# A change to a kernel

A Trainium2 kernel in Tile. Each change is traced through the code before it is run; then its result is given, and at the end why.

## The inputs

The reference program's inputs, by name, type and shape:

~~~text
L0_attn_x: float32 [2, 4096, 256]
L0_attn_sin: float32 [1024, 16]
L0_attn_cos: float32 [1024, 16]
L0_attn_decay: float32 [16, 2, 1]
L0_attn_Wq: float32 [256, 256]
L0_attn_Wv: float32 [256, 256]
L0_attn_Wo: float32 [256, 256]
L0_attn_Wg: float32 [256, 256]
L0_attn_ln_g: float32 [256]
L0_attn_ln_b: float32 [256]
L0_ffn_gate_W: float32 [256, 8]
L0_ffn_W1: float32 [8, 256, 512]
L0_ffn_b1: float32 [8, 512]
L0_ffn_W2: float32 [8, 512, 256]
L0_ffn_b2: float32 [8, 256]
~~~

## The kernel

This version passes the check below.

~~~python
from contextlib import ExitStack
import concourse.bass as bass
import concourse.tile as tile
from concourse import mybir
from concourse.bass import ds, ts
from concourse.masks import make_identity
from concourse._compat import with_exitstack
FP = mybir.dt.float32
I32 = mybir.dt.int32
AF = mybir.ActivationFunctionType
ALU = mybir.AluOpType
AX = mybir.AxisListType
P = 128
TB = 512
NT = TB // P
SL = 256
EPS = 1e-5
FEW = 5
FIRST = 3
LAG = 1
ENG = mybir.EngineType
IN_ORDER = {ENG.PE, ENG.DVE, ENG.Activation, ENG.SP}
SYNC = mybir.DependencyInfo(mybir.DependencyClass.Sync, mybir.DependencyReason.DATA)
GROUPS = (12, 4)
@with_exitstack
def kernel_body(
    ctx: ExitStack,
    tc: tile.TileContext,
    x: bass.AP,
    decay: bass.AP,
    wqT: bass.AP,
    wvT: bass.AP,
    wgT: bass.AP,
    woT: bass.AP,
    ln_g: bass.AP,
    ln_b: bass.AP,
    gate_w: bass.AP,
    w1: bass.AP,
    b1: bass.AP,
    w2: bass.AP,
    b2: bass.AP,
    out: bass.AP,
):
    nc = tc.nc
    B, L, D = x.shape
    H = decay.shape[0]
    E, _, F = w1.shape
    NC = D // P
    NF = F // P
    NB = B * L // TB
    BPS = L // TB
    DH = D // H
    assert sum(GROUPS) == NB
    xb = x.rearrange("b (n t p) d -> (b n) p t d", t=NT, p=P)
    ob = out.rearrange("b (n t p) d -> (b n) p t d", t=NT, p=P)
    const = ctx.enter_context(tc.tile_pool(name="const", bufs=1))
    ctx.enter_context(tc.manual_schedule(engines=IN_ORDER))
    work = ctx.enter_context(tc.tile_pool(name="work", bufs=2))
    small = ctx.enter_context(tc.tile_pool(name="small", bufs=2))
    slot = ctx.enter_context(tc.tile_pool(name="slot", bufs=2))
    ROW = D + 8
    KEPT = NC * F + D + NF + 1
    dram = ctx.enter_context(tc.tile_pool(name="dram", bufs=1, space=bass.MemoryType.DRAM))
    ps_a = ctx.enter_context(tc.tile_pool(name="ps_a", bufs=3, space=bass.MemoryType.PSUM))
    ps_y = ctx.enter_context(tc.tile_pool(name="ps_y", bufs=2, space=bass.MemoryType.PSUM))
    ps_s = ctx.enter_context(tc.tile_pool(name="ps_s", bufs=3, space=bass.MemoryType.PSUM))
    lam_col = const.tile([P, NC], FP, tag="lam_col", name="lam_col")
    x_tiles = {}
    WIDE = 5
    wide_done = []
    def wide_tile(name):
        wide_done.append(False)
        t = work.tile([P, NT, D], FP, tag="x", name=name, bufs=WIDE)
        return t, len(wide_done) - 1
    def wide_is_free():
        return wide_done[-WIDE]
    def load_x(i):
        t, k = wide_tile(f"x_{i}")
        nc.sync.dma_start(out=t, in_=xb[i])
        x_tiles[i] = t, k
    def load_square(name, w):
        t = const.tile([P, NC, D], FP, tag=name, name=name)
        nc.sync.dma_start(out=t, in_=w.rearrange("(c p) o -> p c o", p=P))
        return t
    load_x(0)
    lam_row = const.tile([1, H], FP, tag="lam_row", name="lam_row")
    nc.sync.dma_start(out=lam_row, in_=decay[:, 1, :].rearrange("h x -> x h"))
    wv_sb = load_square("wv_sb", wvT)
    wg_sb = load_square("wg_sb", wgT)
    wq_sb = load_square("wq_sb", wqT)
    lng_sb = const.tile([P, NC], FP, tag="lng", name="lng_sb")
    nc.sync.dma_start(out=lng_sb, in_=ln_g)
    lnb_sb = const.tile([P, NC], FP, tag="lnb", name="lnb_sb")
    nc.sync.dma_start(out=lnb_sb, in_=ln_b)
    wo_sb = load_square("wo_sb", woT)
    gw_sb = const.tile([P, NC, E], FP, tag="gw", name="gw_sb")
    nc.sync.dma_start(out=gw_sb, in_=gate_w.rearrange("(c p) e -> p c e", p=P))
    ident = const.tile([P, P], FP, tag="ident", name="ident")
    make_identity(nc, ident)
    ones = const.tile([P, P], FP, tag="ones", name="ones")
    nc.vector.memset(ones, 1.0)
    tri = const.tile([P, P], FP, tag="tri", name="tri")
    nc.gpsimd.memset(tri, 0.0)
    nc.gpsimd.affine_select(
        out=tri, in_=tri, compare_op=ALU.is_gt, fill=-1.0, base=0,
        pattern=[[1, P]], channel_multiplier=-1,
    )
    lam_ch = const.tile([1, H, DH], FP, tag="lam_ch", name="lam_ch")
    nc.vector.tensor_copy(lam_ch, lam_row.unsqueeze(2).broadcast_to([1, H, DH]))
    eps_sb = const.tile([P, 1], FP, tag="eps", name="eps_sb")
    nc.vector.memset(eps_sb, EPS)
    half_neg = const.tile([P, NT, 1], FP, tag="half_neg", name="half_neg")
    nc.vector.memset(half_neg, -0.5)
    rank_sb = const.tile([P, NT, E], FP, tag="rank", name="rank_sb")
    for e in range(E):
        nc.vector.memset(rank_sb[:, :, e : e + 1], float(E - e))
    within = const.tile([P, E, NT + 1], FP, tag="within", name="within")
    nc.vector.memset(within, 1.0)
    nc.vector.memset(within[:, :, 0:1], 0.0)
    takes = []
    for k in range(2):
        takes.append(const.tile([P, E, NT + 1], FP, tag=f"take_{k}", name=f"take_{k}"))
        nc.vector.memset(takes[k][:, :, NT:], 0.0)
    load_x(1)
    load_x(2)
    kept = const.tile([P, E, KEPT], FP, tag="kept", name="kept")
    w2_sb = const.tile([P, E, NF, D], FP, tag="w2_sb", name="w2_sb")
    for e in range(E):
        nc.vector.memset(kept[:, e, KEPT - 1 :], float(E - e))
    def keep(e, after):
        dma = nc.sync.dma_start(
            out=w2_sb[:, e, :, :], in_=w2[e].rearrange("(c p) d -> p c d", p=P)
        )
        if after is not None:
            tc.add_manual_dep(dma.ins, after, SYNC, reason="not all at once")
        at = 0
        for src, n in (
            (w1[e].rearrange("(c p) f -> p c f", p=P), NC),
            (b2[e : e + 1].partition_broadcast(P), 1),
            (b1[:, ts(e, NF)].unsqueeze(1), 1),
        ):
            size = n * src.shape[-1]
            nc.sync.dma_start(
                out=kept[:, e, at : at + size].rearrange("p (c f) -> p c f", c=n), in_=src
            )
            at += size
    MAXS = 21
    m_tab = const.tile([1, MAXS, E], FP, tag="m_tab", name="m_tab")
    nc.gpsimd.iota(m_tab, [[1, MAXS], [0, E]], base=0, channel_multiplier=0,
                   allow_small_or_imprecise_dtypes=True)
    row_tab = const.tile([1, 2, MAXS, E], FP, tag="row_tab", name="row_tab")
    nc.gpsimd.iota(row_tab[:, 1], [[0, MAXS], [1, E]], base=0, channel_multiplier=0,
                   allow_small_or_imprecise_dtypes=True)
    m_rows = const.tile([1, 4, E], FP, tag="m_rows", name="m_rows")
    nc.vector.tensor_scalar_mul(m_rows, m_tab[:, :4, :], float(SL))
    NONE = 2 * TB * max(GROUPS)
    zeros = const.tile([P, 1, D], FP, tag="zeros", name="zeros")
    nc.gpsimd.memset(zeros, 0.0)
    none = const.tile([P, 2 * E - 1, ROW - D], FP, tag="none", name="none")
    nc.gpsimd.iota(none, [[P, 2 * E - 1], [0, ROW - D]], base=NONE, channel_multiplier=1,
                   allow_small_or_imprecise_dtypes=True)
    nc.gpsimd.memset(none[:, :, 1:2], 0.0)
    def put_none(rows, k, n):
        rows = rows.rearrange("(n p) d -> p n d", p=P)
        return (
            nc.gpsimd.dma_start(out=rows[:, :, :D], in_=zeros.broadcast_to([P, n, D])),
            nc.gpsimd.dma_start(out=rows[:, :, D:], in_=none[:, k : k + n, :]),
        )
    no_rows = dram.tile([E * P, ROW], FP, tag="no_rows", name="no_rows")
    number = const.tile([P, NT, ROW - D], FP, tag="number", name="number")
    nc.gpsimd.iota(number, [[2 * P, NT], [0, ROW - D]], base=0, channel_multiplier=2,
                   allow_small_or_imprecise_dtypes=True)
    class Group:
        def __init__(self, k, n_blocks):
            self.k, self.n_blocks = k, n_blocks
            self.full = max(0, 4 * n_blocks - 7)
            self.rest = 8 * n_blocks + 7 - 2 * self.full
            assert self.rest <= MAXS
            self.cap = n_blocks * TB + P
            self.dump = E * self.cap
            rows = self.dump + (E - 1) * P
            self.xs = dram.tile([rows, ROW], FP, tag=f"xs_{k}", name=f"xs_{k}")
            self.ys = dram.tile(
                [NONE + (2 * E - 1) * P, D], FP, tag=f"ys_{k}", name=f"ys_{k}"
            )
            self.first = const.tile([P, E], FP, tag=f"first_{k}", name=f"first_{k}")
            nc.gpsimd.iota(self.first, [[self.cap, E]], base=0, channel_multiplier=0,
                           allow_small_or_imprecise_dtypes=True)
            self.base = self.first
            self.taken = const.tile([1, E], FP, tag=f"taken_{k}", name=f"taken_{k}")
            nc.vector.memset(self.taken, 0.0)
            self.filled = []
            self.stored = []
            self.dumps = const.tile([1, MAXS, 1], FP, tag=f"dumps_{k}", name=f"dumps_{k}")
            nc.vector.tensor_scalar(
                self.dumps, m_tab[:, :, 0:1], float(E - 1 - self.rest), 0.0, ALU.add, ALU.max
            )
            nc.vector.tensor_scalar(
                self.dumps, self.dumps, float(P), float(self.dump), ALU.mult, ALU.add
            )
            self.off = const.tile([1, MAXS, E], FP, tag=f"off_{k}", name=f"off_{k}")
            nc.vector.scalar_tensor_tensor(
                self.off, m_tab, float(P), self.dumps.broadcast_to([1, MAXS, E]),
                ALU.mult, ALU.subtract,
            )
        def put(self, dma, filled=None):
            key = f"xs_{self.k}"
            tc.declare_no_dep(dma.ins, group=key, reason="rows of their own")
            tc.add_to_no_dep_group(key, dma.ins)
            (self.filled if filled is None else filled).append(dma.ins.name)
        def put_none(self, row, e):
            self.put(nc.gpsimd.dma_start(out=self.xs[ds(row, P), :], in_=no_rows[ts(e, P), :]))
        def get(self, dma, writers):
            tc.add_to_no_dep_group(f"xs_{self.k}", dma.ins)
            for name in writers:
                tc.add_manual_dep(dma.ins, name, SYNC, reason="rows written before")
        def store(self, dma):
            key = f"ys_{self.k}"
            tc.declare_no_dep(dma.ins, group=key, reason="rows of their own")
            tc.add_to_no_dep_group(key, dma.ins)
            self.stored.append(dma.ins.name)
    groups = [Group(k, n) for k, n in enumerate(GROUPS)]
    def put_nones(after):
        for dma in put_none(no_rows, 0, E):
            tc.add_manual_dep(dma.ins, after, SYNC, reason="weights come first")
        for gr in groups:
            for dma in put_none(gr.xs[gr.dump :, :], E, E - 1):
                tc.add_manual_dep(dma.ins, after, SYNC, reason="weights come first")
                gr.put(dma)
    place = {}
    for gr in groups:
        for j in range(gr.n_blocks):
            place[len(place)] = (gr, j)
    def rstd_of(var, name, last=False):
        n = var.shape[1]
        r = small.tile([P, n, 1], FP, tag="rstd", name=f"rstd_{name}", bufs=6)
        if last:
            nc.scalar.activation(r, var, AF.Sqrt, bias=eps_sb)
            nc.vector.reciprocal(r, r)
            return r
        nc.vector.tensor_scalar_add(r, var, EPS)
        nc.gpsimd.tensor_tensor(r, r, half_neg[:, :n, :], ALU.pow)
        return r
    def row_stats(src, name):
        mv = small.tile([P, NT, 2], FP, tag="mv", name=f"mv_{name}")
        for t in range(NT):
            st = small.tile([P, 6], FP, tag="bnst", name=f"bnst_{name}_{t}", bufs=4)
            nc.vector.bn_stats(st, src(t))
            nc.vector.bn_aggr(mv[:, t, :], st)
        return mv
    def normalise(dst, src, mv, r, name):
        less = small.tile([P, 2, 1], FP, tag="less2", name=f"less_{name}")
        nc.vector.scalar_tensor_tensor(
            less, mv[:, 2:, 0:1], -1.0, r[:, 2:, :], ALU.mult, ALU.mult
        )
        for t in range(2):
            nc.vector.tensor_scalar(
                dst[:, t, :], src(t), mv[:, t, 0:1], r[:, t, :], ALU.subtract, ALU.mult
            )
        for t in range(2, NT):
            nc.scalar.activation(
                dst[:, t, :], src(t), AF.Identity, bias=less[:, t - 2, :], scale=r[:, t, :]
            )
    def columns_of(src, dst, name):
        for c in range(NC):
            pt = ps_a.tile([P, TB], FP, tag="pa", name=f"pt_{name}_{c}")
            for t in range(NT):
                nc.tensor.transpose(pt[:, ts(t, P)], src[:, t, ts(c, P)], ident)
            nc.scalar.copy(dst[:, c, :], pt)
    def project(w, xT, o, name):
        ps = ps_a.tile([P, TB], FP, tag="pa", name=name)
        for c in range(NC):
            last = nc.tensor.matmul(
                ps, w[:, c, ts(o, P)], xT[:, c, :], start=(c == 0), stop=(c == NC - 1)
            )
        projected[0] = last.ins.name
        return ps
    projected = [None]
    states = {}
    x1s = {}
    slots = []
    def attention(i):
        x_t, x_k = x_tiles.pop(i)
        xT = work.tile([P, NC, TB], FP, tag="xT", name=f"xT_{i}", bufs=1)
        columns_of(x_t, xT, f"x_{i}")
        yield
        state = work.tile([P, NC, TB], FP, tag="state", name=f"state_{i}")
        for o in range(NC):
            v_ps = project(wv_sb, xT, o, f"v_{i}_{o}")
            first = i % BPS == 0
            nc.vector.tensor_tensor_scan(
                state[:, o, :],
                lam_col[:, o : o + 1].broadcast_to([P, TB]),
                v_ps,
                0.0 if first else states[i - 1][:, o, TB - 1 : TB],
                ALU.mult,
                ALU.add,
            )
        states[i] = state
        yield
        gate = work.tile([P, NC, TB], FP, tag="gate", name=f"gate_{i}")
        for o in range(NC):
            g_ps = project(wg_sb, xT, o, f"g_{i}_{o}")
            nc.scalar.activation(gate[:, o, :], g_ps, AF.Tanh, scale=0.5)
            nc.vector.scalar_tensor_tensor(
                gate[:, o, :], gate[:, o, :], 1.0, g_ps, ALU.add, ALU.mult
            )
        yield
        y = work.tile([P, NC, TB], FP, tag="y", name=f"y_{i}", bufs=1)
        for o in range(NC):
            q_ps = project(wq_sb, xT, o, f"q_{i}_{o}")
            nc.vector.tensor_tensor(y[:, o, :], q_ps, state[:, o, :], ALU.mult)
        yield
        yn = work.tile([P, NT, D], FP, tag="y", name=f"yn_{i}", bufs=1)
        yt = []
        for t2 in range(NT // 2):
            pt = ps_y.tile([P, 2, D], FP, tag="py", name=f"yt_{i}_{t2}")
            for u in range(2):
                for c in range(NC):
                    nc.tensor.transpose(
                        pt[:, u, ts(c, P)], y[:, c, ts(2 * t2 + u, P)], ident
                    )
            yt.append(pt)
        mv = row_stats(lambda t: yt[t // 2][:, t % 2, :], f"y{i}")
        r = rstd_of(mv[:, :, 1:2], f"y{i}")
        yield
        normalise(yn, lambda t: yt[t // 2][:, t % 2, :], mv, r, f"y{i}")
        yield
        yg = work.tile([P, NC, TB], FP, tag="yg", name=f"yg_{i}", bufs=1)
        for c in range(NC):
            pt = ps_a.tile([P, TB], FP, tag="pa", name=f"yc_{i}_{c}")
            for t in range(NT):
                nc.tensor.transpose(pt[:, ts(t, P)], yn[:, t, ts(c, P)], ident)
            nc.scalar.activation(
                yg[:, c, :], pt, AF.Identity,
                bias=lnb_sb[:, c : c + 1], scale=lng_sb[:, c : c + 1],
            )
            nc.vector.tensor_tensor(yg[:, c, :], yg[:, c, :], gate[:, c, :], ALU.mult)
        yield
        rr = work.tile([P, NT, ROW], FP, tag="x1", name=f"x1_{i}", bufs=3)
        nc.vector.tensor_scalar_add(rr[:, :, D:], number, float(2 * TB * place[i][1]))
        for t2 in range(NT // 2):
            o_ps = ps_a.tile([P, 2, D], FP, tag="pa", name=f"ao_{i}_{t2}")
            for u in range(2):
                for c in range(NC):
                    nc.tensor.matmul(
                        o_ps[:, u, :], yg[:, c, ts(2 * t2 + u, P)], wo_sb[:, c, :],
                        start=(c == 0), stop=(c == NC - 1),
                    )
            nc.vector.tensor_tensor(
                rr[:, 2 * t2 : 2 * t2 + 2, :D], o_ps, x_t[:, 2 * t2 : 2 * t2 + 2, :], ALU.add
            )
        wide_done[x_k] = True
        x1 = rr
        mv = row_stats(lambda t: rr[:, t, :D], f"a{i}")
        r = rstd_of(mv[:, :, 1:2], f"a{i}")
        yield
        normalise(x1[:, :, :D], lambda t: rr[:, t, :D], mv, r, f"a{i}")
        x1s[i] = x1
        yield
        x1T = work.tile([P, NC, TB], FP, tag="x1T", name=f"x1T_{i}", bufs=1)
        columns_of(x1, x1T, f"x1_{i}")
        yield
        lg_ps = ps_y.tile([P, NT, E], FP, tag="py", name=f"lg_{i}")
        for t in range(NT):
            for c in range(NC):
                nc.tensor.matmul(
                    lg_ps[:, t, :], x1T[:, c, ts(t, P)], gw_sb[:, c, :],
                    start=(c == 0), stop=(c == NC - 1),
                )
        def stat(name):
            return small.tile([P, NT, 1], FP, tag=name, name=f"{name}_{i}")
        def row(name):
            return small.tile([P, NT, E], FP, tag=name, name=f"{name}_{i}")
        def wide(s):
            return s.broadcast_to([P, NT, E])
        m = stat("m")
        nc.vector.tensor_reduce(m, lg_ps, AX.X, ALU.max)
        less = small.tile([P, NT, E + 1], FP, tag="less_lg", name=f"less_lg_{i}")
        nc.vector.tensor_tensor(less[:, :, :E], lg_ps, wide(m), ALU.subtract)
        hot = small.tile([P, 2, NT, E], FP, tag="hot", name=f"hot_{i}")
        eq = row("eq")
        nc.vector.scalar_tensor_tensor(
            eq, less[:, :, :E], 0.0, rank_sb, ALU.is_equal, ALU.mult
        )
        first = x1[:, :, D + 1 : D + 2]
        nc.vector.tensor_reduce(first, eq, AX.X, ALU.max)
        nc.vector.tensor_tensor(hot[:, 0], eq, wide(first), ALU.is_equal)
        rest = row("rest")
        nc.vector.scalar_tensor_tensor(
            rest, hot[:, 0], -3.0e38, less[:, :, :E], ALU.mult, ALU.add
        )
        nc.vector.tensor_reduce(less[:, :, E:], rest, AX.X, ALU.max)
        g = small.tile([P, NT, E + 1], FP, tag="g", name=f"g_{i}")
        nc.scalar.activation(g, less, AF.Exp)
        eq2 = row("eq2")
        nc.vector.tensor_tensor(eq2, rest, wide(less[:, :, E:]), ALU.is_equal)
        nc.vector.tensor_tensor(eq2, eq2, rank_sb, ALU.mult)
        best = stat("best")
        nc.vector.tensor_reduce(best, eq2, AX.X, ALU.max)
        nc.vector.tensor_tensor(hot[:, 1], eq2, wide(best), ALU.is_equal)
        gr, j = place[i]
        taken = takes[i % 2]
        nc.vector.tensor_tensor(
            taken[:, :, :NT].rearrange("p e t -> p t e"), hot[:, 0], hot[:, 1], ALU.add
        )
        upto = small.tile([P, E * (NT + 1)], FP, tag="upto", name=f"upto_{i}")
        nc.vector.tensor_tensor_scan(
            upto, within.rearrange("p e t -> p (e t)"), taken.rearrange("p e t -> p (e t)"),
            0.0, ALU.mult, ALU.add,
        )
        den = stat("den")
        nc.vector.tensor_reduce(den, g[:, :, :E], AX.X, ALU.add)
        nc.vector.scalar_tensor_tensor(den, den, 1e-8, g[:, :, E:], ALU.mult, ALU.add)
        nc.vector.tensor_scalar_add(den, den, 1.0)
        nc.vector.reciprocal(den, den)
        second = x1[:, :, D + 3 : D + 4]
        nc.vector.tensor_tensor(second, g[:, :, E:], den, ALU.mult)
        nc.vector.tensor_tensor(x1[:, :, D + 2 : D + 3], den, second, ALU.subtract)
        yield
        n_ps = ps_y.tile([P, E, NT + 1], FP, tag="py", name=f"n_{i}")
        nc.tensor.matmul(n_ps, ones, upto, start=True, stop=False)
        nc.tensor.matmul(
            n_ps, tri, taken.rearrange("p e t -> p (e t)"), start=False, stop=True
        )
        at = row("at")
        nc.vector.tensor_tensor(
            at, n_ps[:, :, :NT].rearrange("p e t -> p t e"),
            gr.base.unsqueeze(1).broadcast_to([P, NT, E]), ALU.add,
        )
        base = small.tile([P, E], FP, tag=f"base", name=f"base_{i}")
        nc.vector.tensor_tensor(base, n_ps[:, :, NT], gr.base, ALU.add)
        gr.base = base
        nc.vector.tensor_tensor(
            hot, hot, at.unsqueeze(1).broadcast_to([P, 2, NT, E]), ALU.mult
        )
        pos = small.tile([P, 2, NT, 1], I32, tag="pos", name=f"pos_{i}", bufs=3)
        with nc.allow_low_precision(reason="row numbers are whole and below 2 ** 24"):
            nc.vector.tensor_reduce(
                pos.rearrange("p k t o -> p (k t) o"), hot.rearrange("p k t e -> p (k t) e"),
                AX.X, ALU.add,
            )
        filled = gr.filled
        def scatter(t):
            for k in range(2):
                dma = nc.gpsimd.indirect_dma_start(
                    out=gr.xs,
                    out_offset=bass.IndirectOffsetOnAxis(ap=pos[:, k, t, :], axis=0),
                    in_=x1s[i][:, t, :],
                    in_offset=None,
                )
                gr.put(dma, filled)
                if paced[0] is not None:
                    tc.add_manual_dep(dma.ins, paced[0], SYNC, reason="not all at once")
        to_scatter.extend((scatter, t) for t in range(NT))
        schedule(gr, j)
        if i < FIRST or j == gr.n_blocks - 1:
            scatter_all()
        yield
    fresh = [0]
    to_scatter = []
    paced = [None]
    def scatter_some():
        if to_scatter:
            scatter, t = to_scatter.pop(0)
            scatter(t)
    def scatter_all():
        paced[0] = None
        while to_scatter:
            scatter_some()
    def schedule(gr, j):
        n = max(0, 4 * (j + 1) - 7) - max(0, 4 * j - 7)
        plan_slots(gr, f"{gr.k}_{j}", n, False)
        fresh[0] = n
        if j == gr.n_blocks - 1:
            ends = small.tile([1, E], I32, tag="s_ends", name=f"ends_{gr.k}")
            nc.vector.tensor_copy(ends, gr.base[:1, :])
            for e in range(E):
                row = nc.values_load(
                    ends[:, e : e + 1], engines=[ENG.Pool],
                    min_val=e * gr.cap, max_val=(e + 1) * gr.cap - P,
                )
                gr.put_none(row, e)
            plan_slots(gr, f"{gr.k}_rest", gr.rest, True)
    def plan_slots(gr, name, n, rest):
        if n == 0:
            return
        size = P if rest else SL
        def vec(tag, dtype=FP):
            return small.tile([1, E], dtype, tag=f"s_{tag}", name=f"{tag}_{name}")
        def tab(tag):
            return small.tile([1, MAXS, E], FP, tag=f"s_{tag}", name=f"{tag}_{name}")[:, :n, :]
        def wide(v):
            return v.unsqueeze(1).broadcast_to([1, n, E])
        gone = vec("gone")
        nc.vector.scalar_tensor_tensor(
            gone, gr.taken, float(P), gr.first[:1, :], ALU.mult, ALU.add
        )
        rows = vec("rows", I32)
        nc.vector.scalar_tensor_tensor(
            rows, gr.base[:1, :], float(size - 1 if rest else 0), gone, ALU.add, ALU.subtract
        )
        full = vec("full", I32)
        nc.vector.tensor_single_scalar(
            full, rows, size.bit_length() - 1, ALU.logical_shift_right
        )
        upto = vec("upto")
        nc.vector.tensor_tensor_scan(upto, ones[:1, :E], full, 0.0, ALU.mult, ALU.add)
        below = vec("below")
        nc.vector.tensor_tensor(below, upto, full, ALU.subtract)
        got = tab("got")
        nc.vector.tensor_tensor(got, wide(below), m_tab[:, :n, :], ALU.is_le)
        past = tab("past")
        nc.vector.tensor_tensor(past, wide(upto), m_tab[:, :n, :], ALU.is_le)
        nc.vector.tensor_tensor(got, got, past, ALU.subtract)
        row = vec("row")
        nc.vector.scalar_tensor_tensor(row, below, -float(size), gone, ALU.mult, ALU.add)
        if not rest:
            took = vec("take")
            nc.vector.tensor_reduce(took, got.rearrange("x m e -> x e m"), AX.X, ALU.add)
            nc.vector.scalar_tensor_tensor(
                gr.taken, took, float(size // P), gr.taken, ALU.mult, ALU.add
            )
        off = gr.off if rest else m_rows
        nc.vector.tensor_tensor(row_tab[:, 0, :n, :], wide(row), off[:, :n, :], ALU.add)
        both = small.tile([1, 2, MAXS, E], FP, tag="s_both", name=f"both_{name}", bufs=1)[:, :, :n, :]
        nc.vector.tensor_tensor(
            both, row_tab[:, :, :n, :], got.unsqueeze(1).broadcast_to([1, 2, n, E]), ALU.mult
        )
        plan = small.tile([1, 2, MAXS, 1], I32, tag="s_plan", name=f"plan_{name}", bufs=5)
        with nc.allow_low_precision(reason="row and expert numbers"):
            nc.vector.tensor_reduce(plan[:, :, :n, :], both, AX.X, ALU.add)
        if rest:
            nc.vector.tensor_tensor(
                plan[:, 0, :n, :], plan[:, 0, :n, :], gr.dumps[:, :n, :], ALU.add
            )
        for m in range(n):
            slots.append((gr, f"{name}_{m}", plan, m, size, gr.filled))
        gr.filled = []
    def load_slot(s):
        gr, name, plan, m, size, writers = s
        row = nc.values_load(
            plan[0:1, 0, m, :], engines=[ENG.SP],
            min_val=0, max_val=gr.dump + (E - 1) * P - size,
        )
        xg = slot.tile([P, SL // P, ROW], FP, tag="xg", name=f"xg_{name}", bufs=4)
        xg = xg[:, : size // P, :]
        gr.get(
            nc.sync.dma_start(
                out=xg, in_=gr.xs[ds(row, size), :].rearrange("(p t) d -> p t d", p=P),
            ),
            writers,
        )
        return gr, name, plan, m, size, xg
    def slot_weights(s):
        gr, name, plan, m, size, xg = s
        e = nc.values_load(
            plan[0:1, 1, m, :], engines=[ENG.Activation], min_val=0, max_val=E - 1
        )
        w1_t = slot.tile([P, 1, NC * F], FP, tag="w1", name=f"w1_{name}", bufs=3)
        nc.scalar.copy(w1_t, kept[:, ds(e, 1), : NC * F])
        wb = slot.tile([P, 1, KEPT - NC * F], FP, tag="wb", name=f"wb_{name}", bufs=4)
        nc.scalar.copy(wb, kept[:, ds(e, 1), NC * F :])
        w1_t = w1_t[:, 0, :].rearrange("p (c f) -> p c f", c=NC)
        return gr, name, plan, m, size, xg, w1_t, wb[:, 0, :]
    def slot_columns(s):
        gr, name, plan, m, size, xg, w1_t, wb = s
        xgT = slot.tile([P, NC, SL], FP, tag="xgT", name=f"xgT_{name}")[:, :, :size]
        pt = ps_s.tile([P, NC, SL], FP, tag="ps", name=f"xt_{name}")[:, :, :size]
        for c in range(NC):
            for t in range(size // P):
                nc.tensor.transpose(pt[:, c, ts(t, P)], xg[:, t, ts(c, P)], ident)
        nc.scalar.copy(xgT, pt)
        return gr, name, plan, m, size, xg, xgT, w1_t, wb
    def slot_first(s):
        gr, name, plan, m, size, xg, xgT, w1_t, wb = s
        b1_t = wb[:, D : D + NF]
        hT = slot.tile([P, NF, SL], FP, tag="hT", name=f"hT_{name}")[:, :, :size]
        per = TB // size
        for f0 in range(0, NF, per):
            ph = ps_s.tile([P, per, size], FP, tag="ps", name=f"ph_{name}_{f0}")
            for u in range(per):
                for c in range(NC):
                    mm = nc.tensor.matmul(
                        ph[:, u, :], w1_t[:, c, ts(f0 + u, P)], xgT[:, c, :],
                        start=(c == 0), stop=(c == NC - 1),
                    )
            for u in range(per):
                f = f0 + u
                nc.scalar.activation(
                    hT[:, f, :], ph[:, u, :], AF.Relu, bias=b1_t[:, f : f + 1]
                )
        paced[0] = mm.ins.name
        return gr, name, plan, m, size, xg, hT, wb
    def slot_second(s):
        gr, name, plan, m, size, xg, hT, wb = s
        n_t = size // P
        b2_t = wb[:, :D].unsqueeze(1)
        e = nc.values_load(plan[0:1, 1, m, :], engines=[ENG.PE], min_val=0, max_val=E - 1)
        y = slot.tile([P, SL // P, D], FP, tag="ysl", name=f"ysl_{name}", bufs=4)[:, :n_t, :]
        po = ps_s.tile([P, SL // P, D], FP, tag="ps", name=f"po_{name}")[:, :n_t, :]
        for t in range(n_t):
            for f in range(NF):
                mm = nc.tensor.matmul(
                    po[:, t, :], hT[:, f, ts(t, P)], w2_sb[:, ds(e, 1), f, :],
                    start=(f == 0), stop=(f == NF - 1),
                )
        paced[0] = mm.ins.name
        weight = slot.tile([P, SL // P, 1], FP, tag="weight", name=f"weight_{name}")[:, :n_t, :]
        to = slot.tile([P, SL // P, 1], I32, tag="to", name=f"to_{name}", bufs=4)[:, :n_t, :]
        mine = wb[:, D + NF :]
        nc.vector.scalar_tensor_tensor(
            to, xg[:, :, D + 1 : D + 2], mine, xg[:, :, D : D + 1], ALU.is_equal, ALU.add
        )
        nc.vector.scalar_tensor_tensor(
            weight, xg[:, :, D + 1 : D + 2], mine, xg[:, :, D + 2 : D + 3],
            ALU.is_equal, ALU.mult,
        )
        nc.vector.tensor_tensor(weight, weight, xg[:, :, D + 3 : D + 4], ALU.add)
        nc.vector.tensor_tensor(y, po, b2_t.broadcast_to([P, n_t, D]), ALU.add)
        for t in range(n_t):
            nc.vector.scalar_tensor_tensor(
                y[:, t, :], y[:, t, :], weight[:, t, :], xg[:, t, :D], ALU.mult, ALU.add
            )
        return gr, size, to, y
    def store_slot(s):
        gr, size, to, y = s
        for t in range(size // P):
            gr.store(nc.gpsimd.indirect_dma_start(
                out=gr.ys,
                out_offset=bass.IndirectOffsetOnAxis(ap=to[:, t, :], axis=0),
                in_=y[:, t, :],
                in_offset=None,
            ))
        left[gr.k] -= size // P
        if left[gr.k] == 0:
            to_load.extend((i, h) for i in place if place[i][0] is gr for h in range(HT))
    HT = NT // 2
    def load_sum(i, h):
        gr, j = place[i]
        if wide_is_free():
            y2, k = wide_tile(f"y2_{i}_{h}")
            y2 = y2.rearrange("p (t k) d -> p t k d", k=2)
        else:
            y2, k = work.tile([P, NT, ROW], FP, tag="x1", name=f"y2_{i}_{h}", bufs=3), None
            y2 = y2.rearrange("p t d -> p (t d)")[:, : NT * D]
            y2 = y2.rearrange("p (t k d) -> p t k d", k=2, d=D)
        dma = nc.sync.dma_start(
            out=y2,
            in_=gr.ys[ts(2 * j + h, TB), :].rearrange("(t p k) d -> p t k d", t=HT, p=P),
        )
        for name in gr.stored:
            tc.add_manual_dep(dma.ins, name, SYNC, reason="rows stored before")
        to_weigh.extend((i, h, t, y2, k) for t in range(HT))
        came.extend([clock[0]] * HT)
    def weigh(i, h, t, y2, k):
        if t == 0:
            stats[i, h] = small.tile([P, HT, 2], FP, tag="mvf", name=f"mvf_{i}_{h}", bufs=WIDE + 1)
        z = y2[:, t, 0, :]
        nc.vector.tensor_tensor(z, z, y2[:, t, 1, :], ALU.add)
        st = small.tile([P, 6], FP, tag="bnst", name=f"bnst_f{i}_{h}_{t}", bufs=4)
        nc.vector.bn_stats(st, z)
        nc.vector.bn_aggr(stats[i, h][:, t, :], st)
        if t == HT - 1:
            to_scale.append((i, h, y2, k))
    def scale_of(i, h, y2, k):
        r = rstd_of(stats[i, h][:, :, 1:2], f"f{i}_{h}", not any(left.values()))
        to_less.append((i, h, y2, k, r))
    def less_of(i, h, y2, k, r):
        less = small.tile([P, HT, 1], FP, tag="less", name=f"less_{i}_{h}", bufs=3)
        nc.vector.scalar_tensor_tensor(
            less, stats[i, h][:, :, 0:1], -1.0, r, ALU.mult, ALU.mult
        )
        to_end.append((i, h, y2, k, r, less))
    def end(i, h, y2, k, r, less):
        for t in range(HT):
            z = y2[:, t, 0, :]
            nc.scalar.activation(z, z, AF.Identity, bias=less[:, t, :], scale=r[:, t, :])
        to_write.append((i, h, y2, k))
    def write_out():
        for k in written:
            wide_done[k] = True
        written.clear()
        for i, h, y2, k in to_write:
            nc.sync.dma_start(out=ob[i][:, ts(h, HT), :], in_=y2[:, :, 0, :])
            if k is not None:
                written.append(k)
        to_write.clear()
    loaded, ready, turned, hidden, out_of = [], [], [], [], []
    to_load, to_weigh, to_scale, to_less = [], [], [], []
    to_end, to_write, written = [], [], []
    stats = {}
    left = {gr.k: 2 * gr.full + gr.rest for gr in groups}
    turn = [0]
    clock = [0]
    came = []
    WAY = 4
    debt = [0.0]
    def load_ahead():
        while slots and len(loaded) + len(ready) + len(turned) < 3:
            if to_scatter and len(slots) <= fresh[0]:
                if loaded or ready or turned:
                    break
                scatter_all()
            loaded.append(load_slot(slots.pop(0)))
    def turn_ahead():
        if not turned:
            weights_ahead()
        if ready and not turned:
            turned.append(slot_columns(ready.pop(0)))
    def weights_ahead():
        if loaded and not ready:
            ready.append(slot_weights(loaded.pop(0)))
    def combining():
        return to_load or to_weigh or to_scale or to_less or to_end or to_write
    def some_combining(n):
        write_out()
        while to_end:
            end(*to_end.pop(0))
        parts = list(to_less)
        to_less.clear()
        for k in range(n):
            if to_load and len(to_weigh) <= 2 * HT and wide_is_free():
                load_sum(*to_load.pop(0))
            elif to_weigh and came[0] + WAY <= clock[0]:
                came.pop(0)
                weigh(*to_weigh.pop(0))
            else:
                debt[0] += n - k
                break
        for part in parts:
            less_of(*part)
        while to_scale:
            scale_of(*to_scale.pop(0))
    def half():
        turn[0] ^= 1
        done, size = 0, P
        if turn[0] or not hidden:
            load_ahead()
            turn_ahead()
            if turned:
                size = done = turned[0][4]
                weights_ahead()
                hidden.append(slot_first(turned.pop(0)))
        if not done and (len(hidden) == 2 or (hidden and not turned and not slots)):
            size = done = hidden[0][4]
            out_of.append(slot_second(hidden.pop(0)))
        elif out_of:
            store_slot(out_of.pop(0))
        if done and not turn[0]:
            scatter_some()
        load_ahead()
        turn_ahead()
        if not any(left.values()):
            return done
        todo = 3 * len(to_load) + len(to_weigh)
        debt[0] += todo * size / (P * max(1, 2 * sum(left.values()) - 8))
        clock[0] += size // P
        due = int(debt[0])
        debt[0] -= due
        some_combining(due)
        return done
    steps = {i: attention(i) for i in range(NB)}
    next(steps[0])
    lam_flat = lam_ch.rearrange("x h d -> x (h d)")
    lam_ps = ps_a.tile([P, TB], FP, tag="pa", name="lam_ps")
    for c in range(NC):
        nc.tensor.transpose(lam_ps[:, c : c + 1], lam_flat[:, ts(c, P)], ident[:1, :1])
    nc.vector.tensor_copy(lam_col, lam_ps[:, :NC])
    to_keep = list(range(E))
    for i in range(NB + 2):
        now = sum(s[4] for s in slots + loaded) + sum(s[4] for s in ready + turned)
        now = 2 * min(5 * SL, now - SL * LAG * (i > FEW))
        def fill(parts):
            nonlocal now
            if to_keep:
                keep(to_keep.pop(0), projected[0])
            load_ahead()
            done, part = 0, now / parts
            while now > 0 and done < part:
                size = half() or SL
                done += size
                now -= size
        older, old, new, after = (
            steps[j] if 0 <= j < NB else iter(()) for j in (i - 2, i - 1, i, i + 1)
        )
        next(old, None)
        next(new, None)
        next(older, None)
        next(old, None)
        if i > FEW:
            fill(8)
        next(new, None)
        next(older, None)
        if i > FEW:
            fill(7)
        next(old, None)
        fill(6)
        next(new, None)
        if i == 0:
            nc.vector.tensor_scalar_mul(lng_sb, lng_sb, 0.5)
            nc.vector.tensor_scalar_mul(lnb_sb, lnb_sb, 0.5)
        if i == 1:
            put_nones(projected[0])
        fill(5)
        next(old, None)
        if 0 < i < NB - 2:
            load_x(i + 2)
        next(after, None)
        next(older, None)
        fill(4)
        next(old, None)
        fill(3)
        fill(2)
        fill(1)
    while half() or out_of:
        pass
    spare = 3
    while combining():
        while to_load and (wide_is_free() or spare > 0):
            spare -= not wide_is_free()
            load_sum(*to_load.pop(0))
        parts = list(to_less)
        to_less.clear()
        for _ in range(min(HT, len(to_weigh))):
            weigh(*to_weigh.pop(0))
        while to_scale:
            scale_of(*to_scale.pop(0))
        for part in parts:
            less_of(*part)
        while to_end:
            end(*to_end.pop(0))
        write_out()
def kernel(**inputs):
    import numpy as _np
    import concourse.bacc as _bacc
    import concourse.tile as _tile
    from concourse import mybir as _mybir
    from concourse.bass_utils import run_bass_kernel_spmd as _run
    a = {name[3:]: _np.asarray(v) for name, v in inputs.items()}
    def columns(v):
        return v.reshape(-1, P).T
    laid = {
        "x": a["attn_x"],
        "decay": a["attn_decay"],
        "wqT": a["attn_Wq"].T,
        "wvT": a["attn_Wv"].T,
        "wgT": a["attn_Wg"].T,
        "woT": a["attn_Wo"].T,
        "ln_g": columns(a["attn_ln_g"]),
        "ln_b": columns(a["attn_ln_b"]),
        "gate_w": a["ffn_gate_W"],
        "w1": a["ffn_W1"],
        "b1": columns(a["ffn_b1"]),
        "w2": a["ffn_W2"],
        "b2": a["ffn_b2"],
    }
    nc = _bacc.Bacc("TRN2", target_bir_lowering=False, num_devices=1)
    arrays, args = {}, []
    for name, v in laid.items():
        v = _np.ascontiguousarray(v)
        arrays[f"in_{name}_dram"] = v
        args.append(nc.dram_tensor(f"in_{name}_dram", v.shape, _mybir.dt.from_np(v.dtype), kind="ExternalInput").ap())
    args.append(nc.dram_tensor("out_0_dram", laid["x"].shape, _mybir.dt.float32, kind="ExternalOutput").ap())
    with _tile.TileContext(nc) as tc:
        kernel_body(tc, *args)
    r = _run(nc, [arrays], core_ids=[0])
    return r.results[0]["out_0_dram"]
~~~

## The check

Each version is built for the chip and then run in the instruction-level simulator with its race detector on. The run must end, and the outputs must be finite and agree with the reference within bounds. A version can fail by a data race, a semaphore race, a deadlock, NaN or inf, wrong values, a read of memory that it has not written, or a refusal by the build. The simulator fills memory that was never written with NaN and refuses most reads of bytes that still belong to an earlier tile. Tile gives a tile its slot at its first write; tiles of one tag take their slots in the order in which the code first writes them, while other ready work may be reordered; a deadlock over slots is found when the kernel is built.

## Change 1, to the kernel above

~~~diff
--- before.py
+++ after.py
@@ -70,13 +70,13 @@
     wide_done = []
     def wide_tile(name):
         wide_done.append(False)
-        t = work.tile([P, NT, D], FP, tag="x", name=name, bufs=WIDE)
+        t = work.tile([P, NT, D + E], FP, tag="x", name=name, bufs=WIDE)
         return t, len(wide_done) - 1
     def wide_is_free():
         return wide_done[-WIDE]
     def load_x(i):
         t, k = wide_tile(f"x_{i}")
-        nc.sync.dma_start(out=t, in_=xb[i])
+        nc.sync.dma_start(out=t[:, :, :D], in_=xb[i])
         x_tiles[i] = t, k
     def load_square(name, w):
         t = const.tile([P, NC, D], FP, tag=name, name=name)
@@ -92,9 +92,33 @@
     nc.sync.dma_start(out=lng_sb, in_=ln_g)
     lnb_sb = const.tile([P, NC], FP, tag="lnb", name="lnb_sb")
     nc.sync.dma_start(out=lnb_sb, in_=ln_b)
-    wo_sb = load_square("wo_sb", woT)
     gw_sb = const.tile([P, NC, E], FP, tag="gw", name="gw_sb")
     nc.sync.dma_start(out=gw_sb, in_=gate_w.rearrange("(c p) e -> p c e", p=P))
+    wo_sb = const.tile([P, NC, D + E], FP, tag="wo_sb", name="wo_sb")
+    nc.sync.dma_start(out=wo_sb[:, :, :D], in_=woT.rearrange("(c p) o -> p c o", p=P))
+    gw_sum = const.tile([P, 1, E], FP, tag="gw_sum", name="gw_sum")
+    def route_weights():
+        pt = ps_a.tile([P, NC, NC, P], FP, tag="pa", name="wo_turned")
+        for c in range(NC):
+            for o in range(NC):
+                nc.tensor.transpose(pt[:, o, c, :], wo_sb[:, c, ts(o, P)], ident)
+        turned = work.tile([P, NC, NC, P], FP, tag="yg", name="wo_back", bufs=1)
+        nc.scalar.copy(turned, pt)
+        yield
+        ps = ps_a.tile([P, NC + 1, E], FP, tag="pa", name="wo_gw")
+        for c in range(NC):
+            for o in range(NC):
+                nc.tensor.matmul(
+                    ps[:, c, :], turned[:, o, c, :], gw_sb[:, o, :],
+                    start=(o == 0), stop=(o == NC - 1),
+                )
+        for o in range(NC):
+            nc.tensor.matmul(
+                ps[:, NC, :], ones, gw_sb[:, o, :], start=(o == 0), stop=(o == NC - 1)
+            )
+        nc.vector.tensor_copy(wo_sb[:, :, D:], ps[:, :NC, :])
+        nc.vector.tensor_copy(gw_sum, ps[:, NC:, :])
+        yield
     ident = const.tile([P, P], FP, tag="ident", name="ident")
     make_identity(nc, ident)
     ones = const.tile([P, P], FP, tag="ones", name="ones")
@@ -284,6 +308,14 @@
         xT = work.tile([P, NC, TB], FP, tag="xT", name=f"xT_{i}", bufs=1)
         columns_of(x_t, xT, f"x_{i}")
         yield
+        lg_ps = ps_a.tile([P, NT, E], FP, tag="pa", name=f"lg_{i}")
+        for t in range(NT):
+            for c in range(NC):
+                nc.tensor.matmul(
+                    lg_ps[:, t, :], xT[:, c, ts(t, P)], gw_sb[:, c, :],
+                    start=(c == 0), stop=(c == NC - 1),
+                )
+        nc.scalar.copy(x_t[:, :, D:], lg_ps)
         state = work.tile([P, NC, TB], FP, tag="state", name=f"state_{i}")
         for o in range(NC):
             v_ps = project(wv_sb, xT, o, f"v_{i}_{o}")
@@ -338,18 +370,14 @@
             nc.vector.tensor_tensor(yg[:, c, :], yg[:, c, :], gate[:, c, :], ALU.mult)
         yield
         rr = work.tile([P, NT, ROW], FP, tag="x1", name=f"x1_{i}", bufs=3)
-        nc.vector.tensor_scalar_add(rr[:, :, D:], number, float(2 * TB * place[i][1]))
-        for t2 in range(NT // 2):
-            o_ps = ps_a.tile([P, 2, D], FP, tag="pa", name=f"ao_{i}_{t2}")
-            for u in range(2):
-                for c in range(NC):
-                    nc.tensor.matmul(
-                        o_ps[:, u, :], yg[:, c, ts(2 * t2 + u, P)], wo_sb[:, c, :],
-                        start=(c == 0), stop=(c == NC - 1),
-                    )
-            nc.vector.tensor_tensor(
-                rr[:, 2 * t2 : 2 * t2 + 2, :D], o_ps, x_t[:, 2 * t2 : 2 * t2 + 2, :], ALU.add
-            )
+        for t in range(NT):
+            o_ps = ps_a.tile([P, D + E], FP, tag="pa", name=f"ao_{i}_{t}")
+            for c in range(NC):
+                nc.tensor.matmul(
+                    o_ps, yg[:, c, ts(t, P)], wo_sb[:, c, :],
+                    start=(c == 0), stop=(c == NC - 1),
+                )
+            nc.vector.tensor_tensor(rr[:, t, :], o_ps, x_t[:, t, :], ALU.add)
         wide_done[x_k] = True
         x1 = rr
         mv = row_stats(lambda t: rr[:, t, :D], f"a{i}")
@@ -358,26 +386,22 @@
         normalise(x1[:, :, :D], lambda t: rr[:, t, :D], mv, r, f"a{i}")
         x1s[i] = x1
         yield
-        x1T = work.tile([P, NC, TB], FP, tag="x1T", name=f"x1T_{i}", bufs=1)
-        columns_of(x1, x1T, f"x1_{i}")
-        yield
-        lg_ps = ps_y.tile([P, NT, E], FP, tag="py", name=f"lg_{i}")
-        for t in range(NT):
-            for c in range(NC):
-                nc.tensor.matmul(
-                    lg_ps[:, t, :], x1T[:, c, ts(t, P)], gw_sb[:, c, :],
-                    start=(c == 0), stop=(c == NC - 1),
-                )
         def stat(name):
             return small.tile([P, NT, 1], FP, tag=name, name=f"{name}_{i}")
         def row(name):
             return small.tile([P, NT, E], FP, tag=name, name=f"{name}_{i}")
         def wide(s):
             return s.broadcast_to([P, NT, E])
+        lg = row("lg")
+        nc.vector.tensor_tensor(
+            lg, wide(mv[:, :, 0:1]), gw_sum.broadcast_to([P, NT, E]), ALU.mult
+        )
+        nc.vector.tensor_tensor(lg, x1[:, :, D:], lg, ALU.subtract)
+        nc.vector.tensor_scalar_add(x1[:, :, D:], number, float(2 * TB * place[i][1]))
         m = stat("m")
-        nc.vector.tensor_reduce(m, lg_ps, AX.X, ALU.max)
+        nc.vector.tensor_reduce(m, lg, AX.X, ALU.max)
         less = small.tile([P, NT, E + 1], FP, tag="less_lg", name=f"less_lg_{i}")
-        nc.vector.tensor_tensor(less[:, :, :E], lg_ps, wide(m), ALU.subtract)
+        nc.vector.tensor_tensor(less[:, :, :E], lg, wide(m), ALU.subtract)
         hot = small.tile([P, 2, NT, E], FP, tag="hot", name=f"hot_{i}")
         eq = row("eq")
         nc.vector.scalar_tensor_tensor(
@@ -392,7 +416,8 @@
         )
         nc.vector.tensor_reduce(less[:, :, E:], rest, AX.X, ALU.max)
         g = small.tile([P, NT, E + 1], FP, tag="g", name=f"g_{i}")
-        nc.scalar.activation(g, less, AF.Exp)
+        nc.vector.tensor_tensor(g, less, r.broadcast_to([P, NT, E + 1]), ALU.mult)
+        nc.scalar.activation(g, g, AF.Exp)
         eq2 = row("eq2")
         nc.vector.tensor_tensor(eq2, rest, wide(less[:, :, E:]), ALU.is_equal)
         nc.vector.tensor_tensor(eq2, eq2, rank_sb, ALU.mult)
@@ -640,11 +665,10 @@
         gr, j = place[i]
         if wide_is_free():
             y2, k = wide_tile(f"y2_{i}_{h}")
-            y2 = y2.rearrange("p (t k) d -> p t k d", k=2)
         else:
             y2, k = work.tile([P, NT, ROW], FP, tag="x1", name=f"y2_{i}_{h}", bufs=3), None
-            y2 = y2.rearrange("p t d -> p (t d)")[:, : NT * D]
-            y2 = y2.rearrange("p (t k d) -> p t k d", k=2, d=D)
+        y2 = y2.rearrange("p t d -> p (t d)")[:, : NT * D]
+        y2 = y2.rearrange("p (t k d) -> p t k d", k=2, d=D)
         dma = nc.sync.dma_start(
             out=y2,
             in_=gr.ys[ts(2 * j + h, TB), :].rearrange("(t p k) d -> p t k d", t=HT, p=P),
@@ -767,6 +791,7 @@
     for c in range(NC):
         nc.tensor.transpose(lam_ps[:, c : c + 1], lam_flat[:, ts(c, P)], ident[:1, :1])
     nc.vector.tensor_copy(lam_col, lam_ps[:, :NC])
+    weights = route_weights()
     to_keep = list(range(E))
     for i in range(NB + 2):
         now = sum(s[4] for s in slots + loaded) + sum(s[4] for s in ready + turned)
@@ -786,7 +811,8 @@
         )
         next(old, None)
         next(new, None)
-        next(older, None)
+        if i == 1:
+            next(weights)
         next(old, None)
         if i > FEW:
             fill(8)
@@ -794,6 +820,8 @@
         next(older, None)
         if i > FEW:
             fill(7)
+        if i == 1:
+            next(weights)
         next(old, None)
         fill(6)
         next(new, None)
@@ -807,8 +835,8 @@
         if 0 < i < NB - 2:
             load_x(i + 2)
         next(after, None)
-        next(older, None)
         fill(4)
+        next(old, None)
         next(old, None)
         fill(3)
         fill(2)
~~~

### Trace

1. The diff, hunk by hunk.
 - `wide_tile`: tag "x" grows to `[P, NT, D + E]`; `load_x` fills `[:, :, :D]`.
 - Constants: `wo_sb` becomes `[P, NC, D + E]`; `gw_sum` is new; `route_weights` uses two "pa" tiles and a "yg" tile.
 - `attention` segment 1: x logits go into a "pa" tile, then into `x_t[:, :, D:]`.
 - Output projection: four `[P, D + E]` "pa" tiles, added into all of `rr`.
 - Router: x1T, its copies, one yield and the "py" logits go; `lg` is new; `number` is written later; `g` is scaled by `r`.
 - `load_sum`: both branches flatten the tile.
 - Main loop: two `next(weights)` at i == 1, older called once, old six times.

2. Shapes. `rest = 8 * n_blocks + 7 - 2 * full` counts E - 1 = 7 spare slots, so E = 8. `o_ps` as `[P, 2, D]` in one 2 KiB bank is consistent with D = 256 and NC = 2. Then D + E = 264 = ROW, so `tensor_tensor(rr[:, t, :], o_ps, x_t[:, t, :])` matches. The matmul has N = 264 and writes 1056 bytes, inside a bank. `wo_turned` has 2·2·128 = 512 words, exactly one bank. "yg" keeps its larger 1024-word size. SBUF gains 640 bytes in "x" plus small items and loses 4096 in x1T.

3. Does each generator segment run in its intended place? There are now 11 segments, A0 to A10. Block i gets one call as after, three as new, six as old and one as older: 11. At trip i the order is: old A4, new A1, old A5, new A2, older A10, old A6, new A3, old A7, after A0, old A8, old A9. Block 15 reaches A9 at i = 16 and A10 at i = 17, the last trip. The count agrees.

4. Who writes the new columns before they are read? `x_t[:, :, D:]` is written by ScalarE in A1 of every block and read in A7 one trip later. `wo_sb[:, :, D:]` and `gw_sum` come from the second weights part at i = 1, after A10's place and before old A6. The first A7 is block 0's, also at i = 1 but after fill(5). `ident` and `ones` are closure names already bound by then. Every needed writer comes first.

5. Is "yg", with one slot, taken in a deadlocking order? `turned` is written in weights part 1, read in part 2, and only then does A6 write `yg_0`. "pa" tiles are each consumed right after they are filled, so three slots suffice for the four projection tiles. "py": A4 holds two `yt` tiles until A5, and `n_ps` in A10 comes after A5. The x logits avoid "py", which would otherwise have been requested between A4 and A5. No cycle appears.

6. PSUM bits. The `wo_gw` tile holds three accumulation groups in one bank, run one after another. By the Trainium skill's PSUM page, the first matmul of a group clears bits and not data; a finished group is not accumulated again, so its values stay. The same covers `lg_ps`. No instruction takes two PSUM inputs.

7. Is the algebra right? `turned[:, o, c, :]` has the output column on partitions and the input row free, so the product with `gw_sb[:, o, :]` gives wo·gw for row block c. The logits in `rr` are (x + attention)·gw. Subtracting mean · column sum and multiplying by `r` gives the logits of the normalised row. `r` is positive, so order and ties by maximum survive unscaled. `g` covers all E + 1 columns, the second maximum included, and the -3e38 values stay in `rest`. `lg` reads `x1[:, :, D:]` before `number` overwrites it, and the expert and weight columns are written afterwards. Rounding differs slightly; only a near tie could move.

8. Lifetimes of `mv` and `r`. Both are made in A7 and now read until A9. fill(4) lies between A7 and A8 as before, using "mvf" for its statistics; its "rstd" tiles meet the same interval. A9 follows A8 directly, so no new allocation falls between. `takes`, `hot` and `upto` cross only from A9 to the next trip's A10.

9. Can A10's earlier place let a slot load miss its scatters? `writers` is read at load time, and `fresh[0]` protects only the newest block, so it is enough that `to_scatter` is empty at each A10. By hand:
 - Trip 4: one slot is turned into hidden, four unprocessed remain.
 - Trip 5: block 3 adds four; at the seventh half the pipeline empties and `scatter_all` runs.
 - Trip 6: now = 1536; one half before A10, five after, three of them scattering. One scatter and one pipelined slot remain.
 - Trip 7: fill(8) runs one half, which consumes that slot; the closing `load_ahead` finds nothing ahead and calls `scatter_all` before A10 adds block 5. Seven halves follow, four scattering: zero left.
 - Trip 8 starts with five unprocessed slots and nothing to scatter; the pattern repeats to trip 13, where the last block of the group scatters all.
 - Trips 14 to 16: now = 2560 gives at least five scattering halves for four entries; block 12 has n = 0 and shares its filled list with block 13. Trip 17 scatters all.
 No old slot becomes loadable with pending scatters.

10. "xg" has four slots, yet three ahead plus two hidden make five. The fifth load waits on SP for `slot_second` in the next half. In steady trips the halves fall one per fill: turn 1 in fills 8, 6, 4, 2 and turn 0 in 7, 5, 3, 1. `load_x` stands after fill(5), with no load held. Work between a held load and its second half, A10 and A2, A3, or A8 and A9, needs no later SP transfer. "s_plan" with five slots needs the plan five back finished, which holds at trips 13 and 17.

11. `load_sum`: 4·264 words flattened and cut to 1024 give `[p, 2, 2, 256]`, contiguous and fully written by the DMA. "x1" is released by scatters that are issued no later than before.

12. Forecast weighing: the riskiest change is the earlier A10 beside the `fresh` guard; the forced `scatter_all` in trip 7 and the four scattering halves afterwards close it. The riskiest new read is `wo_sb[:, :, D:]`, closed by `next(weights)` before the first A7. Remaining doubt lies in router near ties and unseen details of slot timing. A pass is expected.

Verdict before the run: it passes the check (chance of passing: 86 in 100).

### Result

The version passed the check.

## Why change 1 passed

A near version deadlocked:

~~~text
DeadlockException: Deadlock detected!
Tile lg_1_313 (needed by I-314, InstMatmult from kernel.py::314) is waiting for a slot of tag 'py' of pool 'ps_y' (bufs=2); all of that tag's slots are held by yt_0_0_287, yt_0_1_292.
If the tiles on a line above must be live at the same time, raise bufs= for their tag or give some of them another tag.
  line 891, in kernel: with _tile.TileContext(nc) as tc:
~~~

From that version to this one:

~~~diff
--- before.py
+++ after.py
@@ -309,5 +309,5 @@
         columns_of(x_t, xT, f"x_{i}")
         yield
-        lg_ps = ps_y.tile([P, NT, E], FP, tag="py", name=f"lg_{i}")
+        lg_ps = ps_a.tile([P, NT, E], FP, tag="pa", name=f"lg_{i}")
         for t in range(NT):
             for c in range(NC):
@@ -666,9 +666,8 @@
         if wide_is_free():
             y2, k = wide_tile(f"y2_{i}_{h}")
-            y2 = y2[:, :, :D].rearrange("p (t k) d -> p t k d", k=2)
         else:
             y2, k = work.tile([P, NT, ROW], FP, tag="x1", name=f"y2_{i}_{h}", bufs=3), None
-            y2 = y2.rearrange("p t d -> p (t d)")[:, : NT * D]
-            y2 = y2.rearrange("p (t k d) -> p t k d", k=2, d=D)
+        y2 = y2.rearrange("p t d -> p (t d)")[:, : NT * D]
+        y2 = y2.rearrange("p (t k d) -> p t k d", k=2, d=D)
         dma = nc.sync.dma_start(
             out=y2,
@@ -813,4 +812,6 @@
         next(old, None)
         next(new, None)
+        if i == 1:
+            next(weights)
         next(old, None)
         if i > FEW:
@@ -820,7 +821,8 @@
         if i > FEW:
             fill(7)
+        if i == 1:
+            next(weights)
         next(old, None)
         fill(6)
-        next(weights, None)
         next(new, None)
         if i == 0:
~~~

The tightest place is the x-logits tile that `attention` now fills between old A4 and old A5. A4 leaves `yt_{i}_0` and `yt_{i}_1` in both "py" slots until `normalise` in A5 has read them. New A1 runs between the two.

The near version took `lg_ps` from `ps_y`, and its message names exactly this: `lg_1` waits while `yt_0_0` and `yt_0_1` hold all of 'py'. The message does not print the closing edge, but the code gives it. `IN_ORDER` covers PE, DVE and Activation. Block 0's `normalise` follows A1's `nc.scalar.copy(x_t[:, :, D:], lg_ps)` on Activation, and on DVE it follows A1's scans. The scans need `v_ps` matmuls queued on PE behind the blocked `lg_1` matmul.

The line `lg_ps = ps_a.tile([P, NT, E], FP, tag="pa", name=f"lg_{i}")` removes that request. The "pa" tag has three slots, and each of its tiles is read within the segment that fills it, before any later segment's instructions in queue order. `n_ps`, still "py", is asked for in A10, after A5. The deciding rule is that at least one of a tag's slots must be freed by instructions not ordered behind the tile that waits for a slot. It comes from the code's manual order and the message.

On a chip. No chip run of this version is shown, and a pass in the simulator leaves that open.

The trace in hindsight. The forecast was right. Step 5 decided it: it says the x logits avoid "py", "which would otherwise have been requested between A4 and A5", which is the near version's deadlock. It did not spell out the in-order DVE and Activation edges that close the cycle.

One count in step 9 is too high. In trip 14, fill(8) runs two halves of 256 before A10 adds its four entries, so one of the five scattering halves finds nothing to scatter. Four follow A10, just enough for the four entries, so the conclusion of step 9 stands. The recount agrees on 11 segments, 640 bytes, 1536 in trip 6 with six halves, and zero scatters left after trip 7.

The pass settles, for the simulator, the doubts of step 12 about router near ties and slot timing. No step rested on left-out lines.

To carry over. When a change adds a PSUM tile to a stage interleaved with another block's stages under a manual order, list which tiles of its tag are still unread at that point and whether their readers are queued behind the new tile's users.
